# A change to a kernel

A Trainium2 kernel in raw Bass. Each change is traced through the code before it is run; then its result is given, and at the end why.

## The inputs

From the reference program:

~~~python
kernel_name = 'mk_gnn_preln_d4_gnn_r32_c1ab6c'
~~~

The reference program's inputs, by name, type and shape:

~~~text
x: float32 [3125, 128]
src: int32 [103125]
dst: int32 [103125]
edge_type_8: int32 [103125]
L0_gnn_W_root: float32 [128, 128]
L0_gnn_W_rel: float32 [128, 128]
L0_gnn_b_rel: float32 [128]
L0_gnn_gamma: float32 [128]
L0_gnn_beta: float32 [128]
L1_gnn_W_self0: float32 [128, 128]
L1_gnn_W_neigh0: float32 [128, 128]
L1_gnn_b0: float32 [128]
L1_gnn_W_self1: float32 [128, 128]
L1_gnn_W_neigh1: float32 [128, 128]
L1_gnn_b1: float32 [128]
L2_gnn_W_src: float32 [128, 128]
L2_gnn_b_src: float32 [128]
L2_gnn_W_dst: float32 [128, 128]
L2_gnn_b_dst: float32 [128]
L2_gnn_att: float32 [8, 16]
L2_gnn_bias_out: float32 [128]
L2_gnn_ln_gamma: float32 [128]
L2_gnn_ln_beta: float32 [128]
L3_gnn_w1: float32 [8, 128, 128]
L3_gnn_sl1: float32 [128, 128]
L3_gnn_b1: float32 [128]
L3_gnn_w2: float32 [8, 128, 128]
L3_gnn_sl2: float32 [128, 128]
L3_gnn_b2: float32 [128]
~~~

## The kernel

This version passes the check below. Parts that the changes do not touch are left out, as marked.

~~~python
from contextlib import ExitStack
import concourse.bass as bass
from concourse import mybir
F32 = mybir.dt.float32
I32 = mybir.dt.int32
F16 = mybir.dt.float16
B16 = mybir.dt.bfloat16
ALU = mybir.AluOpType
ACT = mybir.ActivationFunctionType
AX = mybir.AxisListType
ENG = mybir.EngineType
P = 128
N = 3125
E = 103125
NT = -(-N // P)
NP = NT * P
# ... lines 17 to 40 left out
HI = NT
WD = 4
CELLS = HI * WD
KT = 7
STEPS_OF = 19
SLOTS = STEPS_OF + 1
EPOCHS = 84
MOMENTS_FROM, VARIANCE_AT, ROOT_AT, SHIFT_AT, RELU_FROM = 16, 42, 44, 48, 54
STEPS = EPOCHS * STEPS_OF
QUARTER = STEPS // 4
GROUP = 4
WINDOWS = EPOCHS // GROUP
SPANNED = GROUP * STEPS_OF + 1
CHUNK = 112
# ... lines 55 to 57 left out
assert (WINDOWS - 1) * GROUP * STEPS_OF - (ET - 1) >= CHUNK and RELU_FROM + NT <= EPOCHS
assert EPOCHS % GROUP == 0 and STEPS % 4 == 0 and STEPS >= ET + BLOCKS - 1 and KT * P >= BLOCKS
assert BLOCKS * WD >= N and SLOTS % 4 == 0 and SLOTS // 4 * CELLS <= 512
# ... lines 61 to 64 left out
    def after(self, *marks):
        if self.n:
            self.eng.wait_ge(self.sem, self.n)
        for sem, n in marks:
            self.eng.wait_ge(sem, n)
        return self.eng
    def need(self, *marks):
        for sem, n in marks:
            self.eng.wait_ge(sem, n)
        return self.eng
    def did(self, ins):
        ins.then_inc(self.sem, 1)
        self.n += 1
        return (self.sem, self.n)
# ... lines 79 to 83 left out
    def did(self, ins):
        ins.then_inc(self.sem, 16)
        self.n += 16
        return (self.sem, self.n)
    def now(self):
        return (self.sem, self.n)
def build(nc, a, out):
    with ExitStack() as ctx:
# ... lines 92 to 95 left out
        V = Lane(nc.vector, sem("s_dve"))
        A = Lane(nc.scalar, sem("s_act"))
        T = Lane(nc.tensor, sem("s_pe"))
        G = Lane(nc.gpsimd, sem("s_pool"))
# ... lines 100 to 113 left out
        B1T = trio[:, NP:2 * NP]
        B1 = B1T.rearrange("p (t d) -> p t d", d=P)
# ... lines 116 to 127 left out
        below = {n: sb("tiles_" + n, [P, PAIRS]) for n in ("begun", "ended")}
# ... lines 129 to 135 left out
        zeros = sb("zeros", [P, 512], F16)
# ... lines 137 to 150 left out
        sums = ctx.enter_context(nc.psum_tensor("sums", [P, BANKS * 512], F32))
# ... lines 152 to 155 left out
        adj = dram("adj", [P, (KT * P + SPANNED) * CELLS])
        xs_t, xd_t = dram("xs_t", [NP, RW]), dram("xd_t", [W, RW])
        rel_t = [dram(f"rel_table{j}", [R * NP, P]) for j in (0, 1)]
        rel_tile = dram("rel_tile", [KT * P, P], F16)
        seg_tile = dram("seg_tile", [KT * P, SEG])
        piece_t = dram("piece_t", [HEADS, ET, 4])
        scale_t = dram("scale_t", [PW, HEADS])
        s_in = Dma(sem("s_in"))
        s_x = Dma(sem("s_x"))
        s_par = Dma(sem("s_par"))
        mz = V.did(V.after().memset(X[:, NT - 1, :], 0.0))
        V.did(V.after().memset(srcs[:, ET:ET + U], 0))
        V.did(V.after().memset(rel[:, ET:ET + U], 0.0))
        V.did(V.after().memset(relidx[:, ET:ET + U], 0))
        d0z = V.did(V.after().memset(d0[:, ET:ET + U + 1], 0))
        V.did(V.after().memset(zeros[:, :], 0.0))
        onz = V.did(V.after().memset(ones[:, :], 1.0))
        dense = ExitStack()
        def tmp(stack, name, shape, dt=F32):
            return stack.enter_context(nc.sbuf_tensor(name, shape, dt))
        ground = ExitStack()
        arena = tmp(ground, "chunk_and_window", [P, CHUNK * CELLS])
# ... lines 178 to 184 stand in the diff
        twice = invdeg[:, (4 + 2 * KT) * P:(4 + 3 * KT) * P].rearrange("p (k e) -> p k e", e=P)
        seg = HT[:, 0:KT * 3 * P].rearrange("p (k a e) -> p k a e", k=KT, a=3)
        epochrow = tmp(dense, "epochrow", [1, WINDOWS, 16], I32)
        windowrow = tmp(dense, "windowrow", [1, WINDOWS], I32)
        early = ExitStack()
        srow = arena[:, 0:KT * P].bitcast(I32).rearrange("p (k e) -> p k e", e=P)
        lower = arena[:, KT * P:KT * P + KT * ET // 2].bitcast(B16)
        past = arena[:, 3720:3720 + KT * STEPS // 2].bitcast(B16).rearrange("p (k s) -> p k s", s=STEPS)
        iota_si = arena[:, 3720 + KT * STEPS // 2:3720 + KT * STEPS // 2 + STEPS].bitcast(I32)
        drow = tmp(early, "dst_rows", [P, KT, P], I32)
        dlast = tmp(early, "dst_last", [P, ET], I32)
        hi_i = tmp(early, "hi_i", [P, 2, KT, P], I32)
        digits = tmp(early, "digits", [P, 4, KT, P], B16)
        at_tile = past
        ones16 = tmp(early, "ones16", [P, P], B16)
        iota_s = tmp(early, "iota_s", [P, STEPS], F16)
        ts = tmp(early, "step_tile", [P, STEPS], F16)
        iota_ci = tmp(early, "iota_ci", [P, CELLS], I32)
        pid_i = tmp(early, "pid_i", [P, KT], I32)
# ... lines 204 to 210 stand in the diff
        nc.sync.wait_ge(*d0z)
        s_tabin, s_dlast = Dma(sem("s_tabin")), Dma(sem("s_dst_last"))
        s_dlast.did(nc.sync.dma_start(dlast[:, :], a["dst_last"].to_broadcast([P, ET])))
        s_tabin.did(nc.sync.dma_start(srow[:, :, :], a["src_rows"]))
        s_tabin.did(nc.sync.dma_start(drow[:, :, :], a["dst_rows"]))
        s_tabin.did(nc.sync.dma_start(twice.bitcast(I32), a["next_rows"]))
        nc.sync.wait_ge(*mz)
        s_x.did(nc.sync.dma_start(X[:, 0:NT - 1, :], a["x"][0:(NT - 1) * P, :].rearrange("(t p) d -> p t d", p=P)))
        s_x.did(nc.sync.dma_start(X[0:LAST, NT - 1, :], a["x"][(NT - 1) * P:N, :]))
        raw = {"L1_s0": a["L1_gnn_W_self0"], "L1_n0": a["L1_gnn_W_neigh0"],
               "L1_s1": a["L1_gnn_W_self1"], "L1_n1": a["L1_gnn_W_neigh1"]}
        wraw = {n: invdeg[:, j * P:(j + 1) * P] for j, n in enumerate(raw)}
        for n, src in raw.items():
            s_par.did(nc.sync.dma_start(wraw[n], src))
        for dst, k in ((Wt["L0_rel"], "L0_gnn_W_rel"), (Wt["L0_root"], "L0_gnn_W_root"),
                       (w_sd[:, 0:P], "L2_gnn_W_src"), (w_sd[:, RW:RW + P], "L2_gnn_W_dst"),
# ... lines 227 to 232 left out
        s_par.did(nc.sync.dma_start(bfull["L2_att"][:, :],
                                    a["L2_gnn_att"].rearrange("h (a c) -> a (h c)", a=1).to_broadcast([P, P])))
        for dst, k in ((bfull["L1_b0"], "L1_gnn_b0"), (bfull["L1_b1"], "L1_gnn_b1"),
                       (b_sd[:, 0:P], "L2_gnn_b_src"), (b_sd[:, RW:RW + P], "L2_gnn_b_dst"),
                       (bfull["L2_bias_out"], "L2_gnn_bias_out"), (bfull["L2_ln_gamma"], "L2_gnn_ln_gamma"),
                       (bfull["L2_ln_beta"], "L2_gnn_ln_beta")):
            s_par.did(nc.sync.dma_start(dst[:, :], a[k].rearrange("(a d) -> a d", a=1).to_broadcast([P, P])))
        s_in.did(nc.sync.dma_start(srcs[:, 0:ET], a["src_col"]))
        s_in.did(nc.sync.dma_start(relidx[:, 0:ET], a["type_col"]))
        s_in.did(nc.sync.dma_start(rel[:, 0:ET].bitcast(I32), a["dst_col"]))
        s_in.did(nc.sync.dma_start(d0[:, 0:ET], a["dst_first"].to_broadcast([P, ET])))
        s_in.did(nc.sync.dma_start(pieced[:, :], a["piece_col"]))
        pio = G.did(G.after().iota(pid_i[:, :], pattern=[[P, KT]], base=0, channel_multiplier=1))
        sio = G.did(G.after().iota(iota_si[:, :], pattern=[[1, STEPS]], base=0, channel_multiplier=0))
        io = G.did(G.after().iota(iota_i[:, :], pattern=[[1, P]], base=0, channel_multiplier=0))
        cio = G.did(G.after().iota(iota_ci[:, :], pattern=[[1, CELLS]], base=1, channel_multiplier=0))
        G.did(G.after().memset(ident[:, :], 0.0))
        idn = G.did(G.after().affine_select(out=ident[:, :], in_=ident[:, :], compare_op=ALU.not_equal, fill=1.0,
                                            base=0, pattern=[[-1, P]], channel_multiplier=1))
        paired = G.did(G.after().iota(pairrow[:, :, :], pattern=[[U, IT + 1], [1, 16]], base=0, channel_multiplier=0))
# ... lines 253 to 259 stand in the diff
        V.did(V.after().memset(ones16[:, :], 1.0))
        V.after(s_dlast.now())
        for g in range(KT):
            m = V.did(nc.vector.tensor_scalar(lower[:, g * ET:(g + 1) * ET], dlast[:, :], first_d[:, g:g + 1], 0.0,
                                              ALU.is_lt, ALU.add, accum_out=starts[:, g:g + 1]))
        V.did(V.after().scalar_tensor_tensor(out=starts[:, :], in0=starts[:, :], scalar=float(ET - 1), in1=pid[:, :],
                                             op0=ALU.min, op1=ALU.add))
        V.after(ios)
        for g in range(KT):
            m = V.did(nc.vector.tensor_scalar(past[:, g, :], iota_s[:, :], starts[:, g:g + 1], None, ALU.is_ge))
        T.need(m)
        for j in range(4):
            for g in range(KT):
                counted = nc.tensor.matmul(pb[j][:, 0:QUARTER], ones16[:, :], past[:, g, j * QUARTER:(j + 1) * QUARTER],
                                           start=(g == 0), stop=(g == KT - 1))
        counted = T.did(counted)
        def quarters(t):
# ... lines 277 to 279 left out
        A.did(A.after(hs).activation(digits[:, 1], hi_i[:, 0], ACT.Copy))
        A.did(A.after().activation(digits[:, 3], hi_i[:, 1], ACT.Copy, scale=float(P)))
        V.did(V.after().scalar_tensor_tensor(out=digits[:, 0], in0=hi_i[:, 0], scalar=-float(P), in1=srow[:, :, :],
                                             op0=ALU.mult, op1=ALU.add))
        dg = V.did(V.after().scalar_tensor_tensor(out=digits[:, 2], in0=hi_i[:, 1], scalar=-float(P), in1=drow[:, :, :],
                                                  op0=ALU.mult, op1=ALU.add))
        V.did(V.after(counted).tensor_scalar(quarters(bs[:, :]), bank[:, 0:4, 0:QUARTER], -1.0, None, ALU.add))
        bsd = V.now()
        V.did(V.after().tensor_tensor(ts[:, :], iota_s[:, :], bs[:, :], ALU.subtract))
# ... lines 289 to 295 left out
        G.did(G.after().tensor_tensor(seg[:, :, 1, 1:P], dstf[:, :, 1:P], dstf[:, :, 0:P - 1], ALU.subtract))
        G.did(G.after().tensor_scalar(seg[:, :, 0, :], seg[:, :, 1, :], 1.0, -BIG, ALU.min, ALU.mult))
        G.did(G.after().tensor_scalar(seg[:, :, 1, :], seg[:, :, 1, :], 1.0, -1.0, ALU.min, ALU.mult))
# ... lines 299 to 301 left out
        G.did(G.after().tensor_tensor(twice, twice, dstf, ALU.subtract))
        G.did(G.after().tensor_scalar(twice, twice, 1.0, 1.0, ALU.min, ALU.add))
        relled = G.did(G.after().tensor_tensor(relf, dstf[:, :, :],
                                               dstf[:, :, 0:1].to_broadcast([P, KT, P]), ALU.subtract))
        s_seg = Dma(sem("s_segments"))
        nc.sync.wait_ge(*relled)
        s_seg.did(nc.sync.dma_start(rel_tile.rearrange("(k p) e -> p k e", p=P), relf))
        s_seg.did(nc.sync.dma_start(seg_tile[:, 3 * P:SEG].rearrange("(k p) s -> p k s", p=P), twice))
        s_seg.did(nc.sync.dma_start(seg_tile[:, 0:3 * P].rearrange("(k p) s -> p k s", p=P),
                                    seg[:, :, :, :].rearrange("p k a e -> p k (a e)")))
        T.need(m, A.now(), dg)
        for b, terms in ((4, (0,)), (0, (1,))):
            for j in range(4):
                for k in range(KT):
                    m = nc.tensor.matmul(pb[b + j][:, 0:QUARTER], digits[:, terms[0], k, :],
                                         at_tile[:, k, j * QUARTER:(j + 1) * QUARTER],
                                         start=(k == 0), stop=(k == KT - 1))
            looked = T.did(m)
            if b == 4:
# ... lines 321 to 326 stand in the diff
                for q in (2, 3):
                    m = nc.tensor.matmul(pb[4 + j][:, 0:QUARTER], digits[:, q, k, :],
                                         at_tile[:, k, j * QUARTER:(j + 1) * QUARTER],
                                         start=(k == 0 and q == 2), stop=(k == KT - 1 and q == 3))
        dsts = T.did(m)
        bs0 = bs[0:1, :].rearrange("p (e k) -> p e k", k=STEPS_OF)
        jr = rels[0:1, :].rearrange("p (e k) -> p e k", k=STEPS_OF)
        step = steprow[0:1, :, 0:STEPS_OF]
        V.did(V.after().tensor_copy(b0[:, :], bs0[:, :, 0]))
        V.did(V.after().tensor_tensor(jr, bs0, b0[:, :].unsqueeze(2).to_broadcast([1, EPOCHS, STEPS_OF]), ALU.subtract))
        V.did(V.after().tensor_scalar(step, jr, float(SLOTS // 4), None, ALU.is_ge))
        for q in (2, 3):
            V.did(V.after().scalar_tensor_tensor(out=step, in0=jr, scalar=float(q * SLOTS // 4), in1=step,
                                                 op0=ALU.is_ge, op1=ALU.add))
        V.did(V.after().tensor_scalar(jr, jr, float(CELLS), None, ALU.mult))
        V.did(V.after().scalar_tensor_tensor(out=step, in0=step, scalar=float(512 - SLOTS // 4 * CELLS), in1=jr,
                                             op0=ALU.mult, op1=ALU.add))
        b0w = b0[:, :].rearrange("p (w g) -> p w g", g=GROUP)
        V.did(V.after().tensor_scalar(b0[:, :], b0[:, :], float(CELLS), None, ALU.mult))
        V.did(V.after().tensor_copy(windowrow[:, :], b0w[:, :, 0]))
        V.did(V.after().tensor_tensor(epochrow[0:1, :, 0:GROUP], b0w,
                                      b0w[:, :, 0:1].to_broadcast([1, WINDOWS, GROUP]), ALU.subtract))
# ... lines 349 to 356 stand in the diff
        V.did(V.after().scalar_tensor_tensor(out=inside, in0=rels, scalar=float(WD), in1=inside,
                                             op0=ALU.is_lt, op1=ALU.mult))
        V.did(V.after(looked).scalar_tensor_tensor(out=quarters(rels), in0=bank[:, 0:4, 0:QUARTER], scalar=float(WD),
                                                   in1=quarters(rels), op0=ALU.mult, op1=ALU.add))
        celled = V.did(V.after().scalar_tensor_tensor(out=cells[:, :, :].rearrange("p e k -> p (e k)"), in0=rels,
                                                      scalar=1.0, in1=inside, op0=ALU.add, op1=ALU.mult))
        T.need(idn, s_par.now(), celled)
        for j, n in enumerate(raw):
            tw = T.did(nc.tensor.transpose(pb[4][:, j * P:(j + 1) * P], wraw[n], ident[:, :]))
        A.need(tw)
        for j, n in enumerate(raw):
            A.did(nc.scalar.activation(Wt[n][:, :], pb[4][:, j * P:(j + 1) * P], ACT.Copy))
        wt_ready = A.now()
        last_evac = {b: wt_ready for b in (4, 5, 6, 7)}
        rot = [0]
        def groups(per_bank=4):
# ... lines 373 to 398 left out
        def to(dst, view, func=ACT.Copy):
# ... lines 400 to 407 left out
        def plus_row(dst, row, then=None):
            def evac(ps, tiles, m):
                V.after(m)
                w = row.shape[1]
                rb = row[:, :].unsqueeze(1).to_broadcast([P, len(tiles), w])
# ... lines 413 to 428 left out
        def rows_variance(lo, hi):
            (me, se), (mo, so) = ((halves_of[:, lo:hi, j], halves_of[:, lo:hi, j + 1]) for j in (1, 4))
            twice_mean, diff, var = (st[n][:, lo:hi] for n in ("sum", "diff", "var"))
            V.did(V.after().tensor_tensor(diff, me, mo, ALU.subtract))
            V.did(nc.vector.tensor_tensor(var, se, so, ALU.add))
            V.did(nc.vector.tensor_tensor(twice_mean, me, mo, ALU.add))
            V.did(V.after().scalar_tensor_tensor(out=diff, in0=diff, scalar=P / 4.0, in1=diff, op0=ALU.mult, op1=ALU.mult))
            V.did(V.after().tensor_tensor(var, var, diff, ALU.add))
            return V.did(V.after().tensor_scalar(var, var, 1.0 / P, EPS, ALU.mult, ALU.add))
        def rows_shift(lo, hi, *marks):
            V.did(V.after(*marks).reciprocal(st["rstd"][:, lo:hi], st["sd"][:, lo:hi]))
            return V.did(V.after().scalar_tensor_tensor(out=st["shift"][:, lo:hi], in0=st["sum"][:, lo:hi], scalar=-0.5,
                                                        in1=st["rstd"][:, lo:hi], op0=ALU.mult, op1=ALU.mult))
# ... lines 442 to 450 left out
        def turn_tiles(tiles, m, on_vector=True):
# ... lines 452 to 459 left out
            else:
                A.need(m)
                last_evac[b] = A.did(nc.scalar.activation(cols_of(HT, tiles), pb[b][:, 0:len(tiles) * P], ACT.Copy))
# ... lines 463 to 476 left out
        def zeros_into_banks(start, stop):
            for j in range(BANKS):
                w = 1 if stop else 512
                m = nc.tensor.matmul(pb[j][:, 0:w], zeros[:, 0:P], zeros[:, 0:w], start=start, stop=stop)
# ... lines 481 to 484 left out
        def sum_in_banks(table, index, ready, at_close):
            hots0, summed0 = cnt[hots_n], cnt[summed_n]
            got0 = {s: cnt[s] for s in (*s_row, *s_odd)}
            def gather_rows_of_tiles():
                nc.gpsimd.wait_ge(*tabled)
                nc.gpsimd.wait_ge(*ready)
                for t in range(ET):
                    nc.gpsimd.wait_ge(summed_n, summed0 + max(0, t - 2 * U + 1))
                    nc.gpsimd.indirect_dma_start(
                        slot(t), None, table[:, :],
                        bass.IndirectOffsetOnAxis(ap=index[:, t:t + 1], axis=0)).then_inc(slot_sem(t), 16)
            def compare_rounds():
                nc.vector.wait_ge(summed_n, summed0)
                for i in range(IT):
                    if i > 1:
                        nc.vector.wait_ge(summed_n, summed0 + (i - 1) * U)
                    for k in range(U):
                        t = i * U + k
                        made = nc.vector.tensor_scalar(round_hots(i)[:, k, :], iota[:, :], rel[:, t:t + 1], None,
                                                       ALU.is_equal)
                    made.then_inc(hots_n, 1)
            def places(i):
                return nc.values_load_multi_w_load_instructions(
                    offrow[0:1, i, 0:U], engines=(ENG.PE,), min_val=0, max_val=BANKS * 512 - P,
                    skip_runtime_bounds_check_because="clamped on the chip")[1]
            def add_tiles():
                nc.tensor.wait_ge(*placed)
                place = places(0)
                for i in range(IT):
                    nc.tensor.wait_ge(hots_n, hots0 + i + 1)
                    for k in range(U):
                        t = i * U + k
                        nc.tensor.wait_ge(slot_sem(t), got0[slot_sem(t)] + 16 * (t // (2 * U) + 1))
                        nc.tensor.matmul(sums[:, bass.ds(place[k], P)], slot(t), round_hots(i)[:, k, :],
                                         start=False, stop=False).then_inc(summed_n, 1)
                        if t in LAST_TILE:
                            j = LAST_TILE.index(t)
                            closed = T.did(nc.tensor.matmul(pb[j][:, 0:1], zeros[:, 0:P], zeros[:, 0:1],
                                                            start=False, stop=True))
                            at_close(j, closed, (summed_n, summed0 + t + 1))
                    if i < IT - 1:
                        place = places(i + 1)
# ... lines 527 to 539 left out
        def fold_bank(j, dst, relu=False, **bias):
            lo, own = j * STRIDE, P if j else 0
            end = STRIDE if j < BANKS - 1 else 512
            plain = ACT.Identity if bias else ACT.Copy
            m = A.did(nc.scalar.activation(dst[:, lo + own:lo + end], pb[j][:, own:end], ACT.Relu if relu else plain, **bias))
            if j < BANKS - 1:
                m = A.did(nc.scalar.activation(dst[:, lo + STRIDE:lo + 512], pb[j][:, STRIDE:512], plain, **bias))
            if j:
                head = dst[:, lo:lo + P]
                m = V.did(V.after(m).tensor_tensor(head, head, pb[j][:, 0:P], ALU.add))
                if relu:
                    m = V.did(V.after().tensor_scalar(head, head, 0.0, None, ALU.max))
            return m
        def tiles_of_bank(j):
            return list(range(3 * j, 3 * j + 3 if j < BANKS - 1 else NT))
        def turn_bank(j, src, folded, add):
            T.need(folded[j])
            tiles = tiles_of_bank(j)
            for i, t in enumerate(tiles):
                m = T.did(nc.tensor.transpose(pb[j][:, i * P:(i + 1) * P], src[:, t * P:(t + 1) * P], ident[:, :]))
            last_evac[j] = add(pb[j][:, 0:len(tiles) * P], tiles, m)
# ... lines 561 to 570 stand in the diff
        ehot_n, estep_n, ebuilt_n, eout_n = sem("s_epoch_hots"), sem("s_epoch_steps"), sem("s_epoch_built"), sem("s_epoch_out")
        s_adj = sem("s_adj_stored")
        root_n = sem("s_first_root")
        s_held = [Dma(sem("s_chunk0")), Dma(sem("s_chunk1"))]
# ... lines 575 to 581 stand in the diff
                if e == MOMENTS_FROM:
                    V.need(s_x.now())
                if e > 1:
# ... lines 585 to 593 stand in the diff
                if e == VARIANCE_AT:
# ... lines 595 to 626 stand in the diff
            for w in range(WINDOWS):
                at = nc.values_load_multi_w_load_instructions(
                    epochrow[0:1, w, 0:GROUP], engines=(ENG.Activation,), min_val=0,
                    max_val=(SPANNED - SLOTS) * CELLS, skip_runtime_bounds_check_because="made on the chip from counts")[1]
                if w == 0:
                    nc.scalar.wait_ge(*relled)
                elif w == 1:
                    nc.scalar.wait_ge(*wiped[1])
                elif w:
                    nc.scalar.wait_ge(s_adj, 16 * (w - 1))
                for g in range(GROUP):
                    e = w * GROUP + g
                    if e == 1:
                        nc.scalar.wait_ge(*wiped[0])
                    nc.scalar.wait_ge(ebuilt_n, e + 1)
                    if e:
                        nc.scalar.wait_ge(eout_n, e)
                    nc.scalar.activation(
                        filled[w % 2][:, bass.ds(at[g], SLOTS * CELLS)].rearrange("p (a c) -> p a c", a=4),
                        bank[:, (e % 2) * 4:(e % 2) * 4 + 4, 0:SLOTS // 4 * CELLS], ACT.Copy).then_inc(eout_n, 1)
                    if e == ROOT_AT:
                        A.need(first_norm["variance"])
                        nc.scalar.activation(st["sd"][:, :], st["var"][:, :], ACT.Sqrt).then_inc(root_n, 1)
                    if e == RELU_FROM:
                        A.need(first_norm["shift"])
                    if RELU_FROM <= e < RELU_FROM + NT:
                        first_norm["rows"] = relu_tiles([e - RELU_FROM])
        def store_windows():
            nc.sync.wait_ge(*stepped)
            for w in range(WINDOWS):
                first = nc.sync.value_load(windowrow[0:1, w:w + 1], min_val=0, max_val=KT * P * CELLS)
                if w == WINDOWS - 1:
                    nc.sync.wait_ge(s_adj, 16 * w)
                    nc.sync.wait_ge(ebuilt_n, GROUP * w + 1)
                    load_chunk(0, 1)
# ... lines 662 to 668 stand in the diff
            s_held[b].did(nc.sync.dma_start(held[b][:, :, :, :].rearrange("p b h w -> p (b h w)"),
                                            adj[:, c * CHUNK * CELLS:(c + 1) * CHUNK * CELLS]))
        compare_epochs()
        count_edges()
        move_out()
        store_windows()
        T.need((ebuilt_n, EPOCHS), (eout_n, EPOCHS))
        A.need((eout_n, EPOCHS))
        V.need((estep_n, EPOCHS), (eout_n, EPOCHS))
        build.close()
        dense.close()
        dense = ExitStack()
        AT = tmp(dense, "sumsT", [P, NP])
        held[0] = tmp(dense, "adj_chunk", [P, CHUNK, HI, WD])
        dsum = B1T[:, NP - DST:NP].rearrange("p (b w) -> p b w", w=WD)
        nc.sync.wait_ge(s_adj, 16 * WINDOWS)
        nc.sync.wait_ge(eout_n, EPOCHS)
        nc.sync.wait_ge(ehot_n, EPOCHS)
        nc.sync.wait_ge(ebuilt_n, EPOCHS)
        A.need(s_seg.now())
        def aggregate(order, first, tables, drained, evict, beside=None, after=None):
            for n, c in enumerate(order):
                b = (first + n) % 2
# ... lines 692 to 706 left out
        def keep(c, ps, m):
            A.need(m)
            return A.did(nc.scalar.activation(dst_of(AT, c), ps, ACT.Copy))
        def keep_mean(c, ps, m):
            V.need(m)
            return V.did(nc.vector.tensor_tensor(dst_of(AT, c), ps, dst_of(invdeg, c), ALU.mult))
        part = B1T[:, 0:CHUNK // 2 * 12 * WD].rearrange("p (b h w) -> p b h w", h=12, w=WD)
        def degrees(c, b):
# ... lines 715 to 724 left out
            t = T.did(nc.tensor.matmul(pb[2][:, 0:DST], ones[:, :], B1T[:, NP - DST:NP],
# ... lines 726 to 738 left out
        def index_work():
            nc.vector.wait_ge(*s_in.now())
            V.did(V.after().scalar_tensor_tensor(out=relidx[:, 0:ET], in0=srcs[:, 0:ET], scalar=float(R),
                                                 in1=relidx[:, 0:ET], op0=ALU.mult, op1=ALU.add))
            V.did(V.after().tensor_tensor(rel[:, 0:ET], rel[:, 0:ET].bitcast(I32), d0[:, 0:ET], ALU.subtract))
            V.did(V.after().tensor_copy(d0row[0:1, :, 0:U], d0[0:1, 0:ET + U].rearrange("p (i k) -> p i k", k=U)))
            place, firsts = offrow[0:1, :, 0:U], d0row[0:1, :, 0:U]
            V.did(V.after(paired).scalar_tensor_tensor(out=pairrow[0:1, :, 0:U], in0=pairrow[0:1, :, 0:U], scalar=1.0,
                                                       in1=firsts, op0=ALU.mult, op1=ALU.add))
            places_of(place, firsts)
# ... lines 749 to 751 left out
            V.did(V.after().tensor_scalar(pieceidx[:, :], pieceidx[:, :], float(PAIRS), None, ALU.mult))
            V.did(V.after().scalar_tensor_tensor(out=pieceidx[:, :], in0=pieced[:, :], scalar=-float(P * PAIRS - 1),
                                                 in1=pieceidx[:, :], op0=ALU.mult, op1=ALU.add))
            V.did(V.after(numbered, s_last.now()).tensor_copy(paircol[:, :], pair_i))
            for part in (w_sd[:, 0:RW], w_sd[:, RW:2 * RW], b_sd[:, 0:RW], b_sd[:, RW:2 * RW]):
                V.did(V.after(s_par.now()).tensor_tensor(attw[:, :], part[:, 0:P], bfull["L2_att"][:, :], ALU.mult))
                V.did(V.after().tensor_reduce(part[:, P:RW], attw[:, :].rearrange("p (h c) -> p h c", c=HD), AX.X, ALU.add))
                V.did(V.after().tensor_scalar(part[:, P:RW], part[:, P:RW], 0.2, None, ALU.mult))
            t = edge_of["begun"].bitcast(I32)
            V.did(V.after().tensor_tensor(edge_of["ended"], edge_of["ended"].bitcast(I32), t, ALU.add))
            V.did(V.after().tensor_tensor(edge_of["begun"], t, d0[:, 0:ET], ALU.add))
        def places_of(place, firsts):
            V.did(V.after().tensor_scalar(place, firsts, float(STRIDE), None, ALU.is_ge))
            for j in range(2, BANKS):
                V.did(V.after().scalar_tensor_tensor(out=place, in0=firsts, scalar=float(j * STRIDE),
                                                     in1=place, op0=ALU.is_ge, op1=ALU.add))
            V.did(V.after().scalar_tensor_tensor(out=place, in0=place, scalar=float(P),
                                                 in1=firsts, op0=ALU.mult, op1=ALU.add))
            return V.did(V.after().tensor_scalar(place, place, float(BANKS * 512 - P), None, ALU.min))
        def count_tiles(n, g):
            compare = ALU.is_le if n == "begun" else ALU.is_lt
            V.did(V.after().tensor_tensor(under, edge_of[n].unsqueeze(1).to_broadcast([P, 3, ET]),
                                          paircol[:, 3 * g:3 * g + 3].unsqueeze(2).to_broadcast([P, 3, ET]), compare))
            V.did(V.after().tensor_reduce(below[n][:, 3 * g:3 * g + 3], under, AX.X, ALU.add))
        def while_first(n):
            if n == 0:
                index_work()
            elif n < 6:
                count_tiles("begun", 2 * n - 2)
                count_tiles("begun", 2 * n - 1)
        def while_second(n):
            if n == 0:
                count_tiles("begun", 10)
# ... lines 785 to 789 left out
        for c in range(NCH):
# ... lines 791 to 796 left out
            last_evac[b] = A.did(nc.scalar.activation(B1T[:, s], pb[b][:, 0:CH], ACT.Identity,
                                                      bias=bcol["L0_b_rel"][:, 0:1]))
            V.need(last_evac[b])
            V.did(nc.vector.bn_stats(bn_chunks[:, c, :], B1T[:, c * CH:min((c + 1) * CH, N)]))
# ... lines 801 to 805 left out
        V.did(V.after().tensor_tensor(bn["scale"][:, :], bn["rstd"][:, :], bcol["L0_gamma"][:, :], ALU.mult))
        V.did(V.after().scalar_tensor_tensor(out=bn["shift"][:, :], in0=mean, scalar=-1.0, in1=bn["scale"][:, :],
                                             op0=ALU.mult, op1=ALU.mult))
# ... lines 809 to 812 left out
        for b, tiles in groups():
            m = A.did(nc.scalar.activation(cols_of(HT, tiles), cols_of(B1T, tiles), ACT.Relu, bias=bn["shift"][:, 0:1],
# ... lines 815 to 828 left out
        edge_of = {"begun": B1T[:, 0:ET], "ended": B1T[:, ET:2 * ET]}
        under = B1T[:, 2 * ET:2 * ET + 3 * ET // 2].bitcast(B16).rearrange("p (g t) -> p g t", g=3)
        pair_i = B1T[:, NP - PAIRS:NP].bitcast(I32)
        G.need(h)
        G.did(G.after().iota(edge_of["begun"].bitcast(I32), pattern=[[1, ET]], base=0, channel_multiplier=0))
# ... lines 834 to 836 left out
        for lo, n in ((0, P), (P, P), (2 * P, PW * HEADS // P - 2 * P)):
# ... lines 838 to 841 left out
        s_last.did(nc.sync.dma_start(edge_of["ended"].bitcast(I32), a["dst_last"].to_broadcast([P, ET])))
# ... lines 843 to 867 left out
        V.did(V.after(T.now()).tensor_tensor(X[:, :, :], X[:, :, :],
                                             bfull["L1_b1"][:, :].unsqueeze(1).to_broadcast([P, NT, P]), ALU.add))
# ... lines 870 to 889 left out
        dense.close()
# ... lines 891 to 898 left out
        relrow = tmp(attend, "rel_rows", [1, 3, U * P // 2], F16)
        onerow = tmp(attend, "one_row", [1, P], F16)
# ... lines 901 to 946 left out
        V.did(V.after().tensor_tensor(pairnode[:, :], paircol[:, :], below["begun"][:, :], ALU.subtract))
# ... lines 948 to 950 left out
        V.did(V.after().tensor_tensor(whole[:, :], below["begun"][:, :], below["ended"][:, :], ALU.subtract))
        V.did(V.after().tensor_scalar(whole[:, :], whole[:, :], 1.0, None, ALU.is_equal))
        V.did(V.after(t).tensor_scalar(pairrel[:, :], pb[2][:, 0:PAIRS], float(LASTFIRST), None, ALU.min))
        V.did(V.after().tensor_tensor(pairrel[:, :], pairnode[:, :], pairrel[:, :], ALU.subtract))
        V.did(V.after().scalar_tensor_tensor(out=pairrel[:, :], in0=pairrel[:, :], scalar=1.0, in1=whole[:, :],
                                             op0=ALU.add, op1=ALU.mult))
        V.did(V.after().tensor_scalar(pairrel[:, :], pairrel[:, :], 1.0, None, ALU.subtract))
# ... lines 958 to 961 left out
        s_pd.did(nc.sync.dma_start(pd, a["piece_dst"].to_broadcast([HEADS, PIECES + 2])))
        A.after(T.now(), V.now())
        A.did(nc.scalar.activation(onerow[:, :], ones[0:1, :], ACT.Copy))
        A.did(nc.scalar.activation(heads[:, :, :], ident[0:U, 0:U].unsqueeze(1).to_broadcast([U, HEADS, U]), ACT.Copy))
        A.did(nc.scalar.activation(pb[0][:, 512 - P:512], bfull["L2_att"][:, :], ACT.Copy))
# ... lines 967 to 971 left out
        def rel_columns(r):
            n = min(KEPT, IT - r) * U
            return nc.scalar.activation(pb[0][:, 0:n], rel[:, r * U:r * U + n], ACT.Copy)
        reled = A.did(rel_columns(0))
        tables_stored = s_tab.now()
        wiped = V.did(V.after(T.now()).memset(pairs, 0.0))
# ... lines 978 to 989 left out
        def gather_round_rows():
            nc.gpsimd.wait_ge(*tables_stored)
            for r in range(IT):
                if r >= RING:
                    nc.gpsimd.wait_ge(msg_n, r - RING + 1)
                for c, (lo, hi) in enumerate(PARTS):
                    for k in range(lo, hi):
                        t = r * U + k
                        nc.gpsimd.indirect_dma_start(
                            rows[r % RING][:, k * RW:(k + 1) * RW], None, xs_t[:, :],
                            bass.IndirectOffsetOnAxis(ap=srcs[:, t:t + 1], axis=0)).then_inc(s_rows[r % RING][c], 16)
        def load_round(r):
            first = nc.values_load_multi_w_load_instructions(
                d0row[0:1, r, 0:U], engines=(ENG.SP,), min_val=0, max_val=N,
                skip_runtime_bounds_check_because="a tile's first node, padded to N at most")[1]
# ... lines 1005 to 1010 left out
            for k in range(U):
                nc.sync.dma_start(win[r % 2][:, k * RW:(k + 1) * RW], xd_t[bass.ds(first[k], P), :]).then_inc(s_win[r % 2], 16)
# ... lines 1013 to 1063 left out
        def add_edges():
            T.need(reled, wiped)
# ... lines 1066 to 1112 left out
        def positive_part(r, c):
# ... lines 1114 to 1119 left out
            nc.scalar.activation(line[:, :].rearrange("p (h k) -> p k h", k=U)[:, lo:hi, :], ev[:, :, P:RW], ACT.Copy)
            nc.scalar.activation(rl[:, c, 0:(hi - lo) * P].rearrange("p (k d) -> p k d", d=P), ev[:, :, 0:P],
                                 ACT.Relu, scale=0.8).then_inc(rl_n, 1)
        def put_sums(r, c, at):
# ... lines 1124 to 1126 left out
            for k in range(lo, hi):
                if r or k:
                    nc.scalar.wait_ge(out_n, r * U + k)
                nc.scalar.activation(pairs[:, bass.ds(at[k], P)], pb[6 + q % 2][:, (k - lo) * P:(k - lo + 1) * P],
                                     ACT.Copy).then_inc(out_n, 1)
        def move_rounds():
            A.need(wiped)
            positive_part(0, 0)
            positive_part(0, 1)
            for r in range(IT + 1):
                if r:
                    at = nc.values_load_multi_w_load_instructions(
                        pairrow[0:1, r - 1, 0:U], engines=(ENG.Activation,), min_val=0, max_val=PW - P,
                        skip_runtime_bounds_check_because="made on the chip from the tiles' first nodes")[1]
                if r < IT:
                    nc.scalar.wait_ge(flag_n, r + 1)
                    nc.scalar.activation(firsts[:, :], pb[5][0:KH, 0:P], ACT.Copy).then_inc(first_n, 1)
# ... lines 1144 to 1170 left out
        def logits_part(r, c):
# ... lines 1172 to 1178 left out
            nc.vector.tensor_tensor(lv.rearrange("p (k d) -> p k d", d=P), lv.rearrange("p (k d) -> p k d", d=P),
                                    attps.unsqueeze(1).to_broadcast([P, hi - lo, P]), ALU.mult).then_inc(mul_n, 1)
# ... lines 1181 to 1183 left out
        def messages(r):
            nc.vector.wait_ge(bt_n, r + 1)
            av = pb[4][:, P:P + KH].rearrange("p (h k) -> p k h", k=U).unsqueeze(3).to_broadcast([P, U, HEADS, HD])
            nc.vector.tensor_tensor(msg.rearrange("p (k h c) -> p k h c", h=HEADS, c=HD),
                                    rows[r % RING].rearrange("p (k d) -> p k d", d=RW)[:, :, 0:P]
                                    .rearrange("p k (h c) -> p k h c", c=HD),
                                    av, ALU.mult).then_inc(msg_n, 1)
        def softmax_of_round(r):
# ... lines 1192 to 1203 left out
            nc.vector.tensor_tensor(ex[:, :], logitsT, top[:, :], ALU.subtract).then_inc(z_n, 1)
# ... lines 1205 to 1207 left out
            nc.vector.tensor_tensor(hot[r % 2].rearrange("p (k d) -> p k d", d=P),
                                    iota[:, :].unsqueeze(1).to_broadcast([P, U, P]),
                                    pb[0][:, r % KEPT * U:(r % KEPT + 1) * U].unsqueeze(2).to_broadcast([P, U, P]),
# ... lines 1211 to 1214 left out
            nc.vector.tensor_tensor(ex[:, :], ex[:, :], times, ALU.mult).then_inc(scan_n, 1)
            nc.vector.wait_ge(scan_n, done + 3)
            nc.vector.tensor_tensor_scan(den[:, :], keeps, ex[:, :], 0.0, ALU.mult, ALU.add).then_inc(scan_n, 1)
# ... lines 1218 to 1224 left out
            nc.vector.tensor_tensor(alpha[:, :], ex[:, :], alpha[:, :], ALU.mult).then_inc(alpha_n, 1)
            if r + 2 < IT:
                turned_hots(r + 2, 3)
        def weigh_rounds():
# ... lines 1229 to 1232 left out
            V.did(V.after().tensor_tensor(H[:, :, :], H[:, :, :],
                                          bfull["L2_bias_out"][:, :].unsqueeze(1).to_broadcast([P, NT, P]), ALU.add))
# ... lines 1235 to 1238 left out
            V.did(V.after().tensor_scalar(begins, keeps, 1.0, BIG, ALU.subtract, ALU.mult))
            V.did(V.after().tensor_scalar(finishes, finishes, 1.0, BIG, ALU.subtract, ALU.mult))
            V.did(V.after().memset(single, 1.0))
            odd = [v.rearrange("h (t s) -> h t s", s=2)[:, :, 1] for v in (single, keeps)]
            V.did(V.after().tensor_tensor(odd[0], odd[0], odd[1], ALU.subtract))
# ... lines 1244 to 1279 left out
        for g in range(0, PAIRS, 4):
# ... lines 1281 to 1287 left out
            praw_in[b] = A.did(nc.scalar.activation(praw[:, g:g + len(js), :].rearrange("p j d -> p (j d)"),
                                                    pb[b][:, 0:len(js) * P], ACT.Copy))
# ... lines 1290 to 1292 left out
        m = V.did(V.after().tensor_tensor(local, local, peak, ALU.subtract))
        m = A.did(A.after(m).activation(local, local, ACT.Exp))
        V.did(V.after().memset(padded[:, PIECES:PT * P], 1.0))
        V.did(V.after(m).tensor_tensor(halves(share), halves(local), piece[:, :, 2:4], ALU.mult))
        V.did(V.after().memset(totals[:, PIECES:PT * P], 1.0))
        V.did(V.after().tensor_tensor(weight, share, single, ALU.mult))
        V.did(V.after().tensor_tensor_scan(total, keeps, weight, 0.0, ALU.mult, ALU.add))
# ... lines 1300 to 1308 left out
        m = V.did(V.after().tensor_tensor(ppart[:, :], ppart[:, :], pb[4][:, 0:KH], ALU.mult))
# ... lines 1310 to 1312 left out
        for j in range(PT):
            s_put.did(nc.gpsimd.indirect_dma_start(
                scale_t[:, :], bass.IndirectOffsetOnAxis(ap=pieceidx[:, j:j + 1], axis=0),
# ... lines 1316 to 1319 left out
        V.did(V.after((relcol_n, (IT - 1) // KEPT)).tensor_scalar(d0[:, 0:ET], d0[:, 0:ET], float(LASTFIRST), 0.0, ALU.subtract, ALU.max))
# ... lines 1321 to 1326 left out
        for g, n in ((0, 3), (3, 8), (11, 11), (22, 11)):
            pv = praw[:, g:g + n, :].rearrange("p j (h c) -> p (j h) c", c=HD)
            sv = scale[:, g:g + n, :].rearrange("p j h -> p (j h)").unsqueeze(2).to_broadcast([P, n * HEADS, HD])
            m = V.did(V.need(s_scale.now(), turned_in).tensor_tensor(pv, pv, sv, ALU.mult))
            place = nc.values_load_multi_w_load_instructions(
                pairoff[0:1, g:g + n], engines=(ENG.PE,), min_val=0, max_val=BANKS * 512 - P,
                skip_runtime_bounds_check_because="clamped on the chip")[1]
            T.need(m)
            for j in range(n):
                nc.tensor.matmul(sums[:, bass.ds(place[j], P)], praw[:, g + j, :], phot[:, g + j, :],
# ... lines 1337 to 1357 left out
        def gamma_and_beta(tiles, normed):
            hv = H[:, tiles[0]:tiles[-1] + 1, :]
            gamma, beta = (bfull[n][:, :].unsqueeze(1).to_broadcast([P, len(tiles), P])
                           for n in ("L2_ln_gamma", "L2_ln_beta"))
            m = V.did(V.need(normed).tensor_tensor(hv, hv, gamma, ALU.mult))
# ... lines 1363 to 1380 left out
        def scaled_rows(tiles):
            V.after()
            for t in tiles:
                m = V.did(nc.vector.tensor_scalar(H[:, t, :], X[:, t, :], st["rstd"][:, t:t + 1], st["shift"][:, t:t + 1],
                                                  ALU.mult, ALU.add))
# ... lines 1386 to 1412 left out
        def table_rows(t, table, pair):
            sl = t % len(stage)
            for half in (0, 1):
                b = 2 * pair + half
                T.need(last_evac[b])
                m = T.did(nc.tensor.matmul(pb[b][:, :], HT[:, t * P:(t + 1) * P],
                                           wrel[:, 4 * half:4 * half + 4, :].rearrange("d r e -> d (r e)"),
                                           start=True, stop=True))
                dst = stage[sl][:, 4 * half:4 * half + 4, :].rearrange("p r e -> p (r e)")
                if half == 0:
                    A.need(m, s_rt[sl].now())
                    last_evac[b] = ma = A.did(nc.scalar.activation(dst, pb[b][:, :], ACT.Copy))
# ... lines 1425 to 1461 left out
        def last_rows(j, closed, summed):
            A.need(closed, summed)
            V.need(summed)
            ended.append(fold_bank(j, B1T, relu=True, bias=bcol["L3_b2"][:, 0:1]))
            for i in {0: (), BANKS - 1: (j - 1, j)}.get(j, (j - 1,)):
                turn_bank(i, B1T, ended, add_to_x)
# ... lines 1468 to 1474 left out
def kernel(**inputs):
    import numpy as np
    import concourse.bacc as bacc
    from concourse.bass_utils import run_bass_kernel_spmd
    pad = ET * P - E
    src, dst, typ = (np.ascontiguousarray(inputs[n]) for n in ("src", "dst", "edge_type_8"))
    src = np.concatenate([src, np.zeros(pad, src.dtype)])
    typ = np.concatenate([typ, np.zeros(pad, typ.dtype)])
# ... lines 1483 to 1503 left out
    build(nc, aps, out)
    r = run_bass_kernel_spmd(nc, [{"in_" + n: v for n, v in arrays.items()}], core_ids=[0])
    return r.results[0]["out"]
~~~

## The check

Each version is built for the chip and then run in the instruction-level simulator with its race detector on. The run must end, and the outputs must be finite and agree with the reference within bounds. A version can fail by a data race, a semaphore race, a deadlock, NaN or inf, wrong values, a read of memory that it has not written, or a refusal by the build. The simulator fills memory that was never written with NaN and refuses most reads of bytes that still belong to an earlier tile. The race detector takes semaphore waits and drains, with what follows from them, as order. Queue order serves between TensorE's matmuls and transposes, except in the row-tile case below; on another engine it does not order a compute instruction's write after an earlier compute instruction's read, whatever the distance. It also counts as data races, when nothing orders them, two engines on one PSUM bank and 32-partition quadrant, reads included; two matmuls from different row tiles of one tiling mode into one bank and quadrant; and two Pool instructions in which different Q7 cores both read or both write the same 16 partitions, the cores being counted from each operand's start partition. A wait on an engine's compute instruction covers its earlier compute instructions. Most reads of SBUF or PSUM bytes last written under another tensor's name are refused, padding included.

## Change 1, to the kernel above

~~~diff
--- before.py
+++ after.py
@@ -178,7 +178,7 @@
         los = tmp(dense, "edge_lo", [P, EPOCHS, STEPS_OF], F16)
         cells = tmp(dense, "edge_cell", [P, EPOCHS, STEPS_OF], F16)
         iota_lo = tmp(dense, "iota_lo", [P, P, STEPS_OF], F16)
-        iota_cell = tmp(dense, "iota_cell", [P, CELLS], F16)
+        iota_cell = tmp(dense, "iota_cell", [P, CELLS, STEPS_OF], F16)
         steprow = tmp(dense, "steprow", [1, EPOCHS, 32], I32)
         dstf = invdeg[:, 4 * P:(4 + KT) * P].rearrange("p (k e) -> p k e", e=P)
         relf = invdeg[:, (4 + KT) * P:(4 + 2 * KT) * P].bitcast(F16)[:, 0:KT * P].rearrange("p (k e) -> p k e", e=P)
@@ -204,7 +204,7 @@
         pid = tmp(early, "pid", [P, KT])
         first_d = tmp(early, "block_first", [P, KT])
         starts = tmp(early, "block_starts", [P, KT])
-        bs = tmp(early, "step_block", [P, STEPS])
+        bs = B1T[:, 0:STEPS]
         rels = iota_si[:, :].bitcast(F32)
         inside = lower[:, 0:2 * STEPS].bitcast(F32)
         b0 = tmp(early, "epoch_block", [1, EPOCHS])
@@ -253,7 +253,7 @@
         G.did(G.after().iota(pieceidx[:, :], pattern=[[P, PT]], base=0, channel_multiplier=1))
         ios = A.did(A.after(sio).activation(iota_s[:, :], iota_si[:, :], ACT.Copy))
         iof = A.did(A.after(io).activation(iota[:, :], iota_i[:, :], ACT.Copy))
-        A.did(A.after(cio).activation(iota_cell[:, :], iota_ci[:, :], ACT.Copy))
+        A.need(cio)
         A.did(A.after().activation(iota_lo[:, :, :], iota[:, :].unsqueeze(2).to_broadcast([P, P, STEPS_OF]), ACT.Copy))
         V.did(V.after(pio).tensor_copy(pid[:, :], pid_i[:, :]))
         V.did(V.after().tensor_scalar(first_d[:, :], pid[:, :], float(WD), None, ALU.mult))
@@ -321,6 +321,8 @@
                 lod = A.did(A.after(looked).activation(los[:, :, :].rearrange("p e k -> p (e k)")
                                                        .rearrange("p (j c) -> p j c", c=QUARTER),
                                                        bank[:, 4:8, 0:QUARTER], ACT.Copy))
+        cells_numbered = A.did(nc.scalar.activation(iota_cell[:, :, :],
+                                                    iota_ci[:, :].unsqueeze(2).to_broadcast([P, CELLS, STEPS_OF]), ACT.Copy))
         T.need(lod)
         for j in range(4):
             for k in range(KT):
@@ -349,8 +351,13 @@
         carry = steprow[0:1, :, STEPS_OF:STEPS_OF + 1].rearrange("p (w g) k -> p w (g k)", g=GROUP)
         V.did(V.after().tensor_copy(carry[:, :, 1:GROUP], epochrow[0:1, :, 1:GROUP]))
         V.did(V.after().memset(carry[:, 0:1, 0:1], 0))
-        stepped = V.did(V.after().tensor_tensor(carry[:, 1:WINDOWS, 0], b0w[:, 1:WINDOWS, 0], b0w[:, 0:WINDOWS - 1, 0],
-                                                ALU.subtract))
+        V.did(V.after().tensor_tensor(carry[:, 1:WINDOWS, 0], b0w[:, 1:WINDOWS, 0], b0w[:, 0:WINDOWS - 1, 0],
+                                      ALU.subtract))
+        begun, carried = jr[:, 1:EPOCHS, 0], steprow[0:1, 1:EPOCHS, STEPS_OF]
+        V.did(V.after().tensor_tensor(begun, bs0[:, 1:EPOCHS, 0], bs0[:, 0:EPOCHS - 1, STEPS_OF - 1], ALU.subtract))
+        V.did(V.after().scalar_tensor_tensor(out=jr[:, 1:EPOCHS, 1], in0=carried, scalar=-float(SPANNED * CELLS), in1=begun,
+                                             op0=ALU.add, op1=ALU.mult))
+        stepped = V.did(V.after().tensor_tensor(carried, carried, jr[:, 1:EPOCHS, 1], ALU.subtract))
         V.did(V.after(dsts).scalar_tensor_tensor(out=quarters(rels), in0=quarters(bs[:, :]), scalar=-float(WD),
                                                  in1=bank[:, 4:8, 0:QUARTER], op0=ALU.mult, op1=ALU.add))
         V.did(V.after().tensor_scalar(inside, rels, 0.0, None, ALU.is_ge))
@@ -561,10 +568,10 @@
             return tiles
         early.close()
         build = ExitStack()
-        filled = [tmp(build, "adj_window", [P, SPANNED * CELLS]), arena[:, 0:SPANNED * CELLS]]
+        filled = [tmp(build, "adj_window", [P, (SPANNED + 1) * CELLS]), arena[:, 0:(SPANNED + 1) * CELLS]]
         LO, CELL = P * STEPS_OF // 2, STEPS_OF * CELLS // 2
         hot_lo = [t[:, 0:LO].bitcast(F16).rearrange("p (l k) -> p l k", k=STEPS_OF) for t in (B1T, HT)]
-        hot_cell = [B1T[:, LO + j * CELL:LO + (j + 1) * CELL].bitcast(F16).rearrange("p (k c) -> p k c", c=CELLS)
+        hot_cell = [B1T[:, LO + j * CELL:LO + (j + 1) * CELL].bitcast(F16).rearrange("p (c k) -> p c k", k=STEPS_OF)
                     for j in (0, 1)]
         G.need(V.now(), T.now(), A.now())
         wiped = [G.did(nc.gpsimd.memset(filled[j][:, SLOTS * CELLS * (1 - j):], 0.0)) for j in (0, 1)]
@@ -575,7 +582,7 @@
         held = [None, arena[:, :].rearrange("p (b h w) -> p b h w", h=HI, w=WD)]
         first_norm = {}
         def compare_epochs():
-            V.after()
+            V.after(cells_numbered)
             for e in range(EPOCHS):
                 if e == 1:
                     V.need(s_seg.now())
@@ -585,9 +592,8 @@
                     nc.vector.wait_ge(estep_n, e - 1)
                 nc.vector.tensor_tensor(hot_lo[e % 2][:, :, :], iota_lo[:, :, :],
                                         los[:, e, :].unsqueeze(1).to_broadcast([P, P, STEPS_OF]), ALU.is_equal)
-                nc.vector.tensor_tensor(hot_cell[e % 2][:, :, :],
-                                        iota_cell[:, :].unsqueeze(1).to_broadcast([P, STEPS_OF, CELLS]),
-                                        cells[:, e, :].unsqueeze(2).to_broadcast([P, STEPS_OF, CELLS]),
+                nc.vector.tensor_tensor(hot_cell[e % 2][:, :, :], iota_cell[:, :, :],
+                                        cells[:, e, :].unsqueeze(1).to_broadcast([P, CELLS, STEPS_OF]),
                                         ALU.is_equal).then_inc(ehot_n, 1)
                 if MOMENTS_FROM <= e < MOMENTS_FROM + NT:
                     tile_moments(X, [e - MOMENTS_FROM])
@@ -595,32 +601,40 @@
                     first_norm["variance"] = rows_variance(0, NT)
                 if e == SHIFT_AT:
                     first_norm["shift"] = rows_shift(0, NT, (root_n, 1))
+        def places_of_epoch(e):
+            place = nc.values_load_multi_w_load_instructions(
+                steprow[0:1, e, 0:SLOTS], engines=(ENG.PE,), min_val=0, max_val=SPANNED * CELLS,
+                skip_runtime_bounds_check_because="made on the chip from counts")[1]
+            return [nc.s_assert_within(v, 0, 2048 - CELLS, skip_runtime_bounds_check_because="made on the chip")
+                    for v in place[:STEPS_OF]] + [place[STEPS_OF]]
         def count_edges():
             T.need(stepped, A.now())
+            place = places_of_epoch(0)
             for e in range(EPOCHS):
                 half = sums[:, (e % 2) * 2048:(e % 2 + 1) * 2048]
-                place = nc.values_load_multi_w_load_instructions(
-                    steprow[0:1, e, 0:SLOTS], engines=(ENG.PE,), min_val=0, max_val=(SPANNED - 1) * CELLS,
-                    skip_runtime_bounds_check_because="made on the chip from counts")[1]
-                place = [nc.s_assert_within(v, 0, 2048 - CELLS, skip_runtime_bounds_check_because="made on the chip")
-                         for v in place[:STEPS_OF]] + [place[STEPS_OF]]
                 if e > 1:
                     nc.tensor.wait_ge(eout_n, e - 1)
                 for j in range(4):
-                    nc.tensor.matmul(half[:, j * 512:j * 512 + SLOTS // 4 * CELLS], zeros[:, 0:P],
-                                     zeros[:, 0:SLOTS // 4 * CELLS], start=True, stop=False)
+                    lo, n = (j * 512 + 511, 1) if e > 1 else (j * 512, 512)
+                    nc.tensor.matmul(half[:, lo:lo + n], zeros[:, 0:P], zeros[:, 0:n], start=True, stop=False)
                 nc.tensor.wait_ge(ehot_n, e + 1)
                 for k in range(STEPS_OF):
-                    m = nc.tensor.matmul(half[:, bass.ds(place[k], CELLS)], hot_lo[e % 2][:, :, k], hot_cell[e % 2][:, k, :],
+                    m = nc.tensor.matmul(half[:, bass.ds(place[k], CELLS)], hot_lo[e % 2][:, :, k], hot_cell[e % 2][:, :, k],
                                          start=False, stop=False)
                 m.then_inc(estep_n, 1)
+                carried = place[STEPS_OF]
+                if e + 1 < EPOCHS:
+                    place = places_of_epoch(e + 1)
                 if e:
                     nc.tensor.wait_ge(eout_n, e)
+                    if e == 1:
+                        T.need(*wiped)
                     nc.tensor.matmul(half[:, 0:CELLS], ident[:, :],
-                                     filled[(e - 1) // GROUP % 2][:, bass.ds(place[STEPS_OF], CELLS)],
+                                     filled[(e - 1) // GROUP % 2][:, bass.ds(carried, CELLS)],
                                      start=False, stop=False)
                 for j in range(4):
-                    m = nc.tensor.matmul(half[:, j * 512:j * 512 + 1], zeros[:, 0:P], zeros[:, 0:1], start=False, stop=True)
+                    m = nc.tensor.matmul(half[:, j * 512 + 511:(j + 1) * 512], zeros[:, 0:P], zeros[:, 0:1],
+                                         start=False, stop=True)
                 m.then_inc(ebuilt_n, 1)
         def move_out():
             A.need(stepped)
@@ -662,7 +676,7 @@
                 nc.sync.wait_ge(eout_n, GROUP * (w + 1))
                 if w:
                     nc.sync.wait_ge(s_adj, 16 * w)
-                nc.sync.dma_start(adj[:, bass.ds(first, SPANNED * CELLS)], filled[w % 2][:, :]).then_inc(s_adj, 16)
+                nc.sync.dma_start(adj[:, bass.ds(first, SPANNED * CELLS)], filled[w % 2][:, 0:SPANNED * CELLS]).then_inc(s_adj, 16)
         def load_chunk(c, b, *marks):
             for mark in marks:
                 nc.sync.wait_ge(*mark)
~~~

### Trace

1. Hunks in order.
 - `iota_cell` grows to [P, 100, 19] F16 in `dense`.
 - `bs` moves from an `early` tensor to `B1T[:, 0:1596]`.
 - The ACT fill of `iota_cell` becomes a bare `A.need(cio)`, and the fill returns later as `cells_numbered`.
 - Three V instructions amend column 19 of `steprow`.
 - `filled` gains one cell (7800 words), and `hot_cell` is laid out (c k).
 - V waits on `cells_numbered` and compares in the new layout.
 - `count_edges` loads the next epoch's places early, clears banks through column 511 from e=2, waits on `wiped` at e=1, and stops on column 511.
 - The store takes 7700 of the 7800 columns.

2. Space. `iota_cell` was 200 B and is now 3800 B, so +3600. The printed `early` tensors without `bs` are drow 3584, dlast 3224, hi_i 7168, digits 7168, ones16 256, iota_s 3192, ts 3192, iota_ci 400, four [P,7] tensors 112 and b0 336, together 28632 B. With the old `bs` (6384) the passing peak was D+35016, where D is everything else. The new early phase is D+3600+28632=D+32232. The new build phase is D+3600+31200=D+34800, which is 216 B under a level that already fitted. The arena has 11200 words and its view needs 7800. Space closes.

3. Does `bs` in B1T collide? V writes it from the banks, and V reads it for `ts`, `b0`, `jr`, `begun` and the `dsts` line. `seg` is in HT, `twice` and `wraw` are in `invdeg`. The next printed writer of B1T[0:1216] is `hot_lo[0]`, written by V after `V.after(cells_numbered)`, which waits on V's full count. `hot_cell` covers 1216 to 3116. Omitted lines 289-295 are not judged. The printed uses are ordered.

4. `iota_cell`'s source `iota_ci` is written by Pool, and ACT has waited on `cio` long before. The instruction follows `lod` and writes all 1900 elements (F16 holds 1..100 exactly). V reads after the mark. Could the bytes of `iota_ci`, freed by `early.close()`, be overwritten too soon? Pool waits on `A.now()` before its memset. ACT's first write to `filled[0]` waits on `ebuilt_n` 1, which descends from T's wait on `A.now()`. Closed.

5. Column 19. `starts[b]` is a non-decreasing count plus b, hence strictly increasing, so the block number rises by at most 1 per step. `begun` = bs0[e,0] − bs0[e−1,18] is therefore 0 or 1. For begun=0 the correction is 0 and `carried` stays. For begun=1 it is (carried−7700)·1, and carried minus that gives 7700. All values are far below 2^24, so fp32 arithmetic is exact. `jr` columns 0 and 1 are overwritten after `step` has consumed them, and `rels` is rewritten whole by the `dsts` line. Each instruction passes through `V.after()`. `stepped` is now the last of the three, so T, ACT and SP see the finished row.

6. Is cell 7700..7799 zero and in range? Pool's memset covers `filled[0]` from 2000 and `filled[1]` from 0, both to 7800. ACT's largest offset is (77−20)·100=5700, ending at 7700, so it never touches that cell. The load's max 7700 plus 100 is 7800, the exact width. T's first such read is at e=1, after `T.need(*wiped)`, which unpacks two marks. Pool's memset waits only on counts taken before this phase, so no cycle forms.

7. Clearing. At e=0 and e=1, four 512-column zero matmuls with start=True fill all eight banks, so no column is left unwritten. At e=2, `lo, n` is j·512+511, 1. The Trainium skill's PSUM page states that the first matmul of a group clears written bits over the whole 2 KiB bank in the written quadrants, leaving data. M=128 covers all four quadrants. A step matmul then overwrites its 100 columns on first touch and adds on repeats. Columns 500..511 lie outside the five cells per bank, so 511 is never counted. The closing stop adds zero to column 511, whose bit is set.

8. Does stale data reach a sum? Slot 0 is always written by step 0, so the carry matmul adds onto a valid value; its operand is a written slot (begun=0) or the zero cell (begun=1). Slots past the last step's block do carry old values into `filled`. Epoch e+1 starts at the last block or the next one and copies 20 slots, covering every stale one. Between windows, the next store starts at that block and spans 77, and stores are serialised by `s_adj`. Last trip: block b≥782 starts at step 805+b, so step 1595 reaches block 790. Seven chunks of 112 need blocks 0..783, all of which have a step. The stale tail past 790 is never consumed, as the 3200-wide `AT` cannot hold an eighth chunk.

9. Bank sharing. At e=2 T waits `eout_n` 1, so ACT has left half 0. At e=40 it waits for 39, then hots 41, then `eout_n` 40 before the carry. At e=83 it waits for 82 and 83. ACT waits `ebuilt_n` e+1 before reading, so T and ACT never share a bank. The first wide writes follow `stepped`, `A.now()`, and the earlier `T.need(..., celled)` covering V's bank reads.

10. Prefetch. `carried` is saved before `place` is replaced, and the steps of e are already issued. At e=83 no load of row 84 occurs. At most 21 values are live against 20 before; the register limit is not printed. The loads precede the `eout_n` wait but read only `steprow`, complete at `stepped`.

11. Hot layout. V writes (c k) with `cells` broadcast over c, and T reads `[:, :, k]`: 100 F16 elements at step 19, element-aligned and within 1900. Shapes match `iota_cell`. V still waits `estep_n` e−1 before reuse, and T waits `ehot_n` e+1.

12. Last window: `load_chunk(0, 1)` overwrites the arena, zero cell included. It waits for `ebuilt_n` 81, so e=80, the last reader of `filled[1]`, is done; e=81..83 read `filled[0]`. The 7700-column store matches the destination width.

13. Nothing followed here ends in a failure. The riskiest new access is the carry's read at offset 7700 together with PSUM data left uncleared; `T.need(*wiped)`, the `begun` arithmetic and the bank-wide bit clear close it. Residual doubt lies in registers and omitted uses of B1T. The forecast is a pass.

Verdict before the run: it passes the check (chance of passing: 86 in 100).

### Result

The version passed the check.

## Why change 1 passed

A near version read memory that it had not written, or went out of bounds:

~~~text
RuntimeError: Attempt to read data for psum tensor sums (id: 1) accessed memory that's partially uninitialized
~~~

From that version to this one:

~~~diff
--- before.py
+++ after.py
@@ -616,5 +616,6 @@
                     nc.tensor.wait_ge(eout_n, e - 1)
                 for j in range(4):
-                    nc.tensor.matmul(half[:, j * 512 + 511:(j + 1) * 512], zeros[:, 0:P], zeros[:, 0:1], start=True, stop=False)
+                    lo, n = (j * 512 + 511, 1) if e > 1 else (j * 512, 512)
+                    nc.tensor.matmul(half[:, lo:lo + n], zeros[:, 0:P], zeros[:, 0:n], start=True, stop=False)
                 nc.tensor.wait_ge(ehot_n, e + 1)
                 for k in range(STEPS_OF):
@@ -633,5 +634,6 @@
                                      start=False, stop=False)
                 for j in range(4):
-                    m = nc.tensor.matmul(half[:, j * 512 + 511:(j + 1) * 512], zeros[:, 0:P], zeros[:, 0:1], start=False, stop=True)
+                    m = nc.tensor.matmul(half[:, j * 512 + 511:(j + 1) * 512], zeros[:, 0:P], zeros[:, 0:1],
+                                         start=False, stop=True)
                 m.then_inc(ebuilt_n, 1)
         def move_out():
~~~

The easiest break was removing the per-epoch zeroing. `start=True` clears written bits over a bank's touched quadrants but leaves the data (PSUM skill page), while ACT always copies all 20 slots, columns 0 to 499 of four banks. Nineteen steps, each raising the block by at most one, reach slots 0 to 18 at most, so slot 19 is never counted into.

The near version cleared only column 511 in every epoch. Earlier lookups had written columns 0 to 398 of each bank (`QUARTER` is 399). Slot 19 is columns 400 to 499 of a half's fourth bank, and in epoch 0 nothing printed had written it in bank 3. The message says a read of `sums` was partially uninitialized. It names no instruction; likely this was ACT's first copy. `lo, n = (j * 512 + 511, 1) if e > 1 else (j * 512, 512)` fills both halves once, in epochs 0 and 1. The kernel before the change zeroed 500 columns per bank every epoch.

From epoch 2 the unreached slots can hold old counts (slot 19 keeps its zeros). Within a window the next epoch's copy overwrites them, and between windows the next store does. The carry skips them: when a new block begins, `carried` becomes 7700, the zeroed extra cell of `filled`, guarded by `T.need(*wiped)`. What the kernel does without that redirect is not run.

On a chip. No chip run of this version is shown, and a pass in the simulator leaves that open.

The trace in hindsight. The forecast was right. Step 7 decided it, with steps 5, 6 and 8 closing the stale data. Recounted: 35016 against 34800 bytes, offset 5700 ending at 7700, and waits 39, 41 and 40 at e=40 all hold. Step 8 did not say that slot 19 is never reached, which is why the full first clears are indispensable. Step 2's 3224 bytes and step 8's `805+b` rest on ET = 806, whose definition is left out. Step 3 rests on omitted lines for other uses of B1T. The pass settles, for the simulator and build, the register doubt of step 10 and the space and B1T doubts.

To carry over. When a PSUM clear shrinks to one column because `start=True` resets the whole bank's bits, check that every column later copied out was written once, and that no stale column left by the uncleared data is used as a sum.
